# A change to a kernel

A Trainium2 kernel in raw Bass. Each change is traced through the code before it is run; then its result is given, and at the end why.

## The inputs

From the reference program:

~~~python
kernel_name = 'mk_macaron_d1_jaxref_r4_d4a4eb'
~~~

The reference program's inputs, by name, type and shape:

~~~text
L0_attn_x: float32 [2, 2048, 256]
L0_attn_norm_w: float32 [256]
L0_attn_W_in: float32 [1024, 256]
L0_attn_conv_w: float32 [512, 1, 4]
L0_attn_conv_b: float32 [512]
L0_attn_W_dt: float32 [512, 512]
L0_attn_b_dt: float32 [512]
L0_attn_W_B: float32 [16, 512]
L0_attn_W_C: float32 [16, 512]
L0_attn_A_log: float32 [512, 16]
L0_attn_D_param: float32 [512]
L0_attn_W_out: float32 [256, 512]
L0_attn_residual_scale: float32 []
L0_ffn_w1: float32 [1024, 256]
L0_ffn_b1: float32 [1024]
L0_ffn_w2: float32 [256, 1024]
L0_ffn_b2: float32 [256]
~~~

## The kernel

This version passes the check below. Parts that the changes do not touch are left out, as marked.

~~~python
from contextlib import ExitStack
import concourse.bass as bass
from concourse import mybir
F32 = mybir.dt.float32
ALU = mybir.AluOpType
ACT = mybir.ActivationFunctionType
P = 128
B, L, D = 2, 2048, 256
E = 512
N = 16
H = 1024
TAPS = 4
KD, KE, KH = D // P, E // P, H // P
TT = 256
TILES = L // TT
G = B * TT // P
COLS = B * TT
S = 10
W = S + 1
ROWS = KE * B * N
CB = 12
CT = CB * S
BLOCKS = -(-L // S)
PAIRS_BODY = 12
BODY = 2 * CB
TURNS = BLOCKS // BODY
TAIL = -(-(BLOCKS - TURNS * BODY) // 2) * 2
CHUNKS = 2 * TURNS + -(-TAIL // CB)
LP = ((CHUNKS + 1) * CB + 1) * S + 8
HALF = CT // 2
SPLIT = G // 2
DT_MID, DT_HALF = (0.1 + 0.001) / 2, (0.1 - 0.001) / 2
A_HALF = 5.0
DTA_HALF = 8.0
SHARP = 0.5
CLAMP = 20.0
BUFS = 2
FIRST = 1
def prime(nc, sems, bufs=()):
# ... lines 40 to 46 left out
    def __init__(self, eng, sem, per, turn):
        self.eng, self.sem, self.base, self.n, self.per = eng, sem, turn * per + FIRST, 0, per
# ... lines 49 to 55 left out
def hold(eng, settled, sem, value):
    if not isinstance(value, int):
        value = eng.to_reg(value)
        eng.wait_ge(*settled)
    eng.wait_ge(sem, value)
class FfnWeights:
    def __init__(self, nc, ctx, dram, tag):
        def sb(name, shape):
            return ctx.enter_context(nc.sbuf_tensor(f"{tag}_{name}", shape, F32))
        def sem(name):
            return ctx.enter_context(nc.semaphore(f"{tag}_{name}"))
        self.dram = dram
# ... lines 68 to 73 left out
        self.ident = sb("ident", [P, P])
        self.ones = sb("ones", [P, P])
        self.mhalf = sb("mhalf", [P, G])
# ... lines 77 to 84 left out
        self.filled = sem("w_filled")
# ... lines 86 to 125 left out
class RowNorm:
    STEPS = 3 * G + 1 - G
    def __init__(self, nc, ctx, tag, eps, mhalf, consts):
        self.st = ctx.enter_context(nc.sbuf_tensor(f"{tag}_st", [P, G, 6], F32))
        self.mv = ctx.enter_context(nc.sbuf_tensor(f"{tag}_mv", [P, G, 2], F32))
        self.ve = ctx.enter_context(nc.sbuf_tensor(f"{tag}_ve", [P, G], F32))
        self.rs = ctx.enter_context(nc.sbuf_tensor(f"{tag}_rs", [P, G], F32))
        self.var_ready = ctx.enter_context(nc.semaphore(f"{tag}_var_ready"))
        self.rstd_ready = ctx.enter_context(nc.semaphore(f"{tag}_rstd_ready"))
        self.eps, self.mhalf, self.consts = eps, mhalf, consts
# ... lines 136 to 151 left out
class Ffn:
    DVE_STEPS = 2 * G
    def __init__(self, nc, ctx, tag, w, psT, psM, psO):
        def sb(name, shape):
            return ctx.enter_context(nc.sbuf_tensor(f"{tag}_{name}", shape, F32))
        def sem(name):
            return ctx.enter_context(nc.semaphore(f"{tag}_{name}"))
# ... lines 159 to 163 left out
        self.norm = RowNorm(nc, ctx, f"{tag}_ln", 1e-5, w.mhalf[:], w.consts)
# ... lines 165 to 230 left out
def pre_stage(nc, dram):
    with ExitStack() as ctx:
        def sb(name, shape):
            return ctx.enter_context(nc.sbuf_tensor(name, shape, F32))
        def sem(name):
            return ctx.enter_context(nc.semaphore(name))
        psT = ctx.enter_context(nc.psum_tensor("p_psT", [P, KD, COLS], F32))
        psM = ctx.enter_context(nc.psum_tensor("p_psM", [P, 2, COLS], F32))
        psB = ctx.enter_context(nc.psum_tensor("p_psB", [P, 2, COLS], F32))
        psO = ctx.enter_context(nc.psum_tensor("p_psO", [P, G, D], F32))
# ... lines 241 to 256 left out
        sq = sb("sq", [P, G, D])
        ss = sb("ss", [P, G])
# ... lines 259 to 296 left out
        u_ready = sem("u_ready")
# ... lines 298 to 301 left out
        DVE_B = 2 * G + G + (TAPS - 1) * KE + 1
        ACT_B = 2
        NP = 2 * KE + KE + 1
# ... lines 305 to 345 left out
                    sp.dma_start(dram["bc"][:, :, steps(i)],
                                 bcs[:].rearrange("p (b t) -> p b t", b=B)).then_inc(bc_out, 16)
# ... lines 348 to 360 left out
            def _(pool):
                w.on_pool(pool)
                def body(i, ahead):
                    ln2.on_pool(pool, i)
                    pool.wait_ge(ms_ready, i + 1)
                    pool.tensor_tensor(rr[:], v2[:], w.mhalf[:], ALU.pow).then_inc(rms_ready, 1)
                    if ahead == 2:
                        ffn.norm.on_pool(pool, i + 2)
                ffn.norm.on_pool(pool, 0)
                ffn.norm.on_pool(pool, 1)
                with pool.Fori(0, TILES - 2) as i:
                    body(i, 2)
                body(TILES - 2, 1)
                body(TILES - 1, 0)
# ... lines 375 to 559 left out
def scan_stage(nc, dram):
    with ExitStack() as ctx:
        def sb(name, shape):
            return ctx.enter_context(nc.sbuf_tensor(name, shape, F32))
        def sem(name):
            return ctx.enter_context(nc.semaphore(name))
        decay = sb("decay", [P, 2, CB, ROWS * W])
        dtc = sb("dtc", [P, 2, KE * B, CT])
        uc = [sb(f"uc{h}", [P, KE * B, HALF]) for h in range(2)]
        bc = [sb(f"bc{q}", [P, 2, B * N, S]) for q in range(3)]
        inp = sb("inp", [P, ROWS, W])
        h = sb("h", [P, ROWS, W])
        hc = sb("hc", [P, 2, ROWS, 2 * S])
        yc = sb("yc", [P, 2, KE * B, CT])
        a16 = sb("a16", [P, KE * N])
        ones = sb("sc_ones", [P, P])
        ident = sb("sc_ident", [P, P])
        sq = sb("sc_sq", [P, B, KE * N])
        ss = sb("sc_ss", [P, B])
        qs = sb("qs", [P, B])
        rc = sb("rc", [P, B])
        mhalf = sb("mhalf", [P, B])
        u0 = sb("u0", [P, KE * B, 2])
        b0 = sb("b0", [P, B, N, 2])
        psQ = ctx.enter_context(nc.psum_tensor("psQ", [P, 512], F32))
        psY = ctx.enter_context(nc.psum_tensor("psY", [P, 2, 512], F32))
        s_in = sem("s_in")
        dt_in = [sem(f"dt_in{q}") for q in range(2)]
        u_in = [sem(f"u_in{q}") for q in range(2)]
        bc_in = [sem(f"bc_in{q}") for q in range(3)]
        blk_out = sem("blk_out")
        consts = sem("s_consts")
        filled = sem("s_filled")
        zeroed = sem("s_zeroed")
        a_steps = sem("a_steps")
        tanh_done = sem("tanh_done")
        decay_ready = sem("decay_ready")
        inp_ready = sem("inp_ready")
        carry_ready = sem("carry_ready")
        h_ready = sem("h_ready")
        sq_ready = sem("sq_ready")
        sum_ready = sem("sum_ready")
        sum_copied = sem("sum_copied")
        norm_ready = sem("norm_ready")
        hc_ready = sem("hc_ready")
        y_summed = sem("y_summed")
        y_copied = sem("y_copied")
        y_out = [sem(f"y_out{q}") for q in range(2)]
        prime(nc, [inp_ready, hc_ready, carry_ready, sum_copied, *y_out], [y_copied, y_summed])
        def rows(ap):
            return ap.rearrange("p (c b n) e -> p c b n e", c=KE, b=B)
        drow = decay[:].rearrange("p q k (c b n e) -> p q k c b n e", c=KE, b=B, e=W)
        NCH = KE * N
        cut = [round(q * NCH / CB) for q in range(CB + 1)]
        with nc.Block() as block:
            @block.sync
            def _(sp):
# ... lines 617 to 621 left out
                def relayout(c):
                    for q in range(2):
                        for b in range(B):
                            sp.dma_start(
                                dram["blk"][bass.ds(c * CB, CB), q, b, :, :].rearrange("k n t -> n k t"),
                                dram["bc"][q * N:(q + 1) * N, b, bass.ds(c * CT + 1 - q, CT)]
                                .rearrange("n (k t) -> n k t", t=S)).then_inc(blk_out, 16)
                def load_dt(c, q):
                    sp.dma_start(dtc[:, q], dram["dt"][:, :, bass.ds(c * CT + 1, CT)]).then_inc(dt_in[q], 16)
                def load_u(c, half):
                    sp.dma_start(uc[half][:], dram["u"][:, :, bass.ds(c * CT + 1 + half * HALF, HALF)]
                                 ).then_inc(u_in[half], 16)
                def load_bc(j, q):
                    sp.dma_start(bc[q][:], dram["blk"][bass.ds(j, 1)].rearrange("o q b n t -> o (q b n t)")
                                 .broadcast_to([P, 2 * B * N * S])).then_inc(bc_in[q], 16)
                def store_y(c, q, pairs, copied):
                    hold(sp, (s_in, 64), y_copied, BUFS + copied)
                    sp.dma_start(dram["y"][:, :, bass.ds(c * CT, pairs * 2 * S)],
                                 yc[:, q, :, 0:pairs * 2 * S]).then_inc(y_out[q], 16)
                load_dt(0, 0)
                relayout(0)
                load_u(0, 0)
                sp.wait_ge(blk_out, 64)
                load_bc(0, 0)
                load_bc(1, 1)
                load_dt(1, 1)
                def turn(t, first, slots, tail=False):
                    j0 = t * BODY
                    for s in range(first, slots):
                        c, cs, q = t * 2 + s // CB, s % CB, s // CB % 2
                        more = not tail or s // CB == 0
                        if cs == 0:
                            hold(sp, (s_in, 64), inp_ready, FIRST + c * CB)
                            load_u(c, 1)
                            if more:
                                relayout(c + 1)
                            if not tail:
                                hold(sp, (s_in, 64), tanh_done, c * NCH + NCH)
                                load_dt(c + 2, q)
                        if cs == 6 and more:
                            hold(sp, (s_in, 64), inp_ready, FIRST + c * CB + 6)
                            load_u(c + 1, 0)
                        if not tail or s + 2 < slots:
                            if cs == CB - 2:
                                hold(sp, (s_in, 64), blk_out, c * 64 + 128)
                            hold(sp, (s_in, 64), hc_ready, FIRST + j0 + s)
                            load_bc(j0 + s + 2, (s + 2) % 3)
                        if s == 14 and not tail:
                            store_y(t * 2, 0, PAIRS_BODY // 2, t * PAIRS_BODY + PAIRS_BODY // 2)
                        if s == BODY + 2:
                            store_y(t * 2 + 1, 1, PAIRS_BODY // 2, t * PAIRS_BODY + PAIRS_BODY)
                turn(0, 0, 3)
                with sp.Fori(0, TURNS) as t:
                    turn(t, 3, BODY + 3)
                turn(TURNS, 3, TAIL, tail=True)
                half = PAIRS_BODY // 2
                store_y(TURNS * 2, 0, half, TURNS * PAIRS_BODY + half)
                store_y(TURNS * 2 + 1, 1, TAIL // 2 - half, TURNS * PAIRS_BODY + TAIL // 2)
                for q in range(2):
                    sp.wait_ge(y_out[q], FIRST + 16 * (TURNS + 1))
            @block.gpsimd
            def _(pool):
                pool.memset(ident[:], 0.0).then_inc(filled, 1)
                pool.memset(ones[:], 1.0 / CLAMP ** 2).then_inc(filled, 1)
                pool.memset(mhalf[:], -0.5).then_inc(filled, 1)
                pool.wait_ge(filled, 3)
                pool.affine_select(out=ident[:], in_=ident[:], compare_op=ALU.not_equal, fill=1.0,
                                   base=0, pattern=[[-1, P]], channel_multiplier=1).then_inc(consts, 1)
                with pool.Fori(0, TURNS * BODY + TAIL) as c:
                    pool.wait_ge(sum_copied, FIRST + c + 1)
                    pool.wait_ge(decay_ready, c + 1)
                    pool.wait_ge(carry_ready, FIRST + c)
                    pool.tensor_tensor(rc[:], qs[:], mhalf[:], ALU.pow).then_inc(norm_ready, 1)
            @block.tensor
            def _(pe):
                pe.wait_ge(consts, 1)
                def total(c):
                    pe.wait_ge(sq_ready, c * B + B)
                    pe.wait_ge(sum_copied, FIRST + c)
                    pe.matmul(psQ[:, 0:B], ones[:], ss[:], start=True, stop=True).then_inc(sum_ready, 1)
                def readout(p, pl, n0, n1):
                    if n0 == 0:
                        pe.wait_ge(hc_ready, FIRST + p * 2 + 2)
                        pe.wait_ge(y_copied, p + 1)
                    for n in range(n0, n1):
                        rhs = hc[:, pl % 2].rearrange("p (c n) t -> p c n t", n=N)[:, :, n, :]
                        mm = pe.matmul(psY[:, pl % 2, 0:KE * B * 2 * S], ident[:], rhs,
                                       start=(n == 0), stop=(n == N - 1))
                    if n1 == N:
                        mm.then_inc(y_summed, 1)
                def turn(t, first, slots, tail=False):
                    for s in range(first, slots):
                        if not (tail and s == slots - 1):
                            total(t * BODY + s + 1)
                        if s % 2 == 0 and s > 0:
                            readout(t * 12 + s // 2 - 1, s // 2 - 1, N // 2, N)
                        if s % 2 == 1:
                            last = tail and s == slots - 1
                            readout(t * 12 + s // 2, s // 2, 0, N if last else N // 2)
                total(0)
                turn(0, 0, 1)
                with pe.Fori(0, TURNS) as t:
                    turn(t, 1, BODY + 1)
                turn(TURNS, 1, TAIL, tail=True)
            @block.scalar
            def _(act):
                act.wait_ge(s_in, 64)
                act.activation(a16[:], a16[:], ACT.Tanh, scale=SHARP / (A_HALF + 1e-8)).then_inc(a_steps, 1)
                act.wait_ge(a_steps, 1)
                act.activation(a16[:], a16[:], ACT.Exp, scale=A_HALF / SHARP).then_inc(a_steps, 1)
                act.wait_ge(a_steps, 3)
                def squares(c):
                    act.wait_ge(h_ready, c + 1)
                    for b in range(B):
                        act.activation(sq[:, b, :].rearrange("p (c n) -> p c n", c=KE), rows(h[:])[:, :, b, :, S],
                                       ACT.Square, accum_out=ss[:, b:b + 1]).then_inc(sq_ready, 1)
                def tanhs(c, q, lo, hi, blocks=CB):
                    for m in range(lo, hi):
                        k, n = m // N, m % N
                        act.activation(drow[:, q, 0:blocks, k, :, n, 1:].rearrange("p k b e -> p b k e"),
                                       dtc[:, q, k * B:(k + 1) * B, 0:blocks * S].rearrange("p b (k e) -> p b k e", e=S),
                                       ACT.Tanh, scale=a16[:, m:m + 1]).then_inc(tanh_done, 1)
                def decays(q, k):
                    ap = decay[:, q, k, :].rearrange("p (r e) -> p r e", e=W)[:, :, 1:]
                    act.activation(ap, ap, ACT.Exp, scale=DTA_HALF / SHARP).then_inc(decay_ready, 1)
                def copy_y(t, pl):
                    half, o = pl // 6, pl % 6 * 2 * S
                    if pl % 6 == 0:
                        act.wait_ge(y_out[half], FIRST + t * 16)
                    act.wait_ge(y_summed, BUFS + t * PAIRS_BODY + pl + 1)
                    act.activation(yc[:, half, :, o:o + 2 * S],
                                   psY[:, pl % 2, 0:KE * B * 2 * S].rearrange("p (c t) -> p c t", t=2 * S),
                                   ACT.Copy).then_inc(y_copied, 1)
                squares(0)
                act.wait_ge(dt_in[0], 16)
                tanhs(0, 0, 0, NCH)
                act.wait_ge(tanh_done, NCH)
                decays(0, 0)
                def turn(t, first, slots, tail=False):
                    for s in range(first, slots):
                        c, cs, q = t * 2 + s // CB, s % CB, s // CB % 2
                        more = not tail or s // CB == 0
                        if not (tail and s == slots - 1):
                            squares(t * BODY + s + 1)
                        if cs < CB - 1 and not (tail and s == slots - 1):
                            decays(q, cs + 1)
                        if s % 2 == 1 and s >= 3:
                            copy_y(t, s // 2 - 1)
                        if cs == 0 and more:
                            act.wait_ge(dt_in[1 - q], (t + s // BODY) * 16 + 16 + q * 16)
                            act.wait_ge(h_ready, c * CB + 1)
                        if more:
                            tanhs(c + 1, 1 - q, cut[cs], cut[cs + 1], TAIL - CB if tail else CB)
                        if cs == CB - 1:
                            act.wait_ge(tanh_done, c * NCH + 2 * NCH)
                            decays(1 - q, 0)
                turn(0, 0, 2)
                with act.Fori(0, TURNS) as t:
                    turn(t, 2, BODY + 2)
                turn(TURNS, 2, TAIL, tail=True)
                copy_y(TURNS, TAIL // 2 - 1)
            @block.vector
            def _(dve):
                dve.memset(decay[:, 0].rearrange("p k (r e) -> p k r e", e=W)[:, :, :, 0], 0.0).then_inc(zeroed, 1)
                dve.memset(decay[:, 1].rearrange("p k (r e) -> p k r e", e=W)[:, :, :, 0], 0.0).then_inc(zeroed, 1)
                dve.wait_ge(a_steps, 2)
                dve.tensor_scalar(a16[:], a16[:], -SHARP / (DTA_HALF + 1e-8), None, ALU.mult).then_inc(a_steps, 1)
                dve.wait_ge(zeroed, 2)
                dve.wait_ge(filled, 3)
                dve.wait_ge(s_in, 64)
                dve.tensor_tensor(
                    h[:, :, S].rearrange("p (c b n) -> p c b n", c=KE, b=B),
                    u0[:, :, 0].rearrange("p (c b) -> p c b", b=B).unsqueeze(3).broadcast_to([P, KE, B, N]),
                    b0[:, :, :, 0].unsqueeze(1).broadcast_to([P, KE, B, N]),
                    ALU.mult).then_inc(h_ready, 1)
                def copy_sum(c):
                    dve.wait_ge(sum_ready, c + 1)
                    dve.tensor_scalar(qs[:], psQ[:, 0:B], 1.0, None, ALU.max).then_inc(sum_copied, 1)
                def inputs(k, q):
                    half, o = k // 6, k % 6 * S
                    dve.tensor_tensor(
                        inp[:, :, 1:].rearrange("p (c n) e -> p c n e", c=KE * B),
                        uc[half][:, :, o:o + S].unsqueeze(2).broadcast_to([P, KE * B, N, S]),
                        bc[q][:, 0].unsqueeze(1).broadcast_to([P, KE, B * N, S]),
                        ALU.mult).then_inc(inp_ready, 1)
                def scan(k, q, j):
                    dve.wait_ge(norm_ready, j + 1)
                    dve.tensor_tensor(rows(inp[:])[:, :, :, :, 0], rows(h[:])[:, :, :, :, S],
                                      rc[:].unsqueeze(1).unsqueeze(3).broadcast_to([P, KE, B, N]),
                                      ALU.mult).then_inc(carry_ready, 1)
                    dve.wait_ge(carry_ready, FIRST + j + 1)
                    dve.tensor_tensor_scan(h[:].rearrange("p r e -> p (r e)"),
                                           decay[:, q, k, :], inp[:].rearrange("p r e -> p (r e)"),
                                           0.0, ALU.mult, ALU.add).then_inc(h_ready, 1)
                copy_sum(0)
                dve.wait_ge(u_in[0], 16)
                dve.wait_ge(bc_in[0], 16)
                inputs(0, 0)
                def turn(t, slots):
                    for s in range(slots):
                        j, c, cs, q = t * BODY + s, t * 2 + s // CB, s % CB, s // CB
                        last = slots == TAIL and s == slots - 1
                        scan(cs, q, j)
                        dve.wait_ge(h_ready, j + 2)
                        pl = s // 2
                        if s % 2 == 0:
                            dve.wait_ge(y_summed, t * PAIRS_BODY + pl + 1)
                        dve.tensor_tensor(
                            hc[:, pl % 2, :, s % 2 * S:(s % 2 + 1) * S].rearrange("p (c r) e -> p c r e", c=KE),
                            h[:, :, 0:S].rearrange("p (c r) e -> p c r e", c=KE),
                            bc[s % 3][:, 1].unsqueeze(1).broadcast_to([P, KE, B * N, S]),
                            ALU.mult).then_inc(hc_ready, 1)
                        if last:
                            continue
                        copy_sum(j + 1)
                        k = (cs + 1) % CB
                        if k == 0:
                            dve.wait_ge(u_in[0], c * 16 + 32)
                        if k == 6:
                            dve.wait_ge(u_in[1], c * 16 + 16)
                        r, turns = (s + 1) % 3, t * 8 + (s + 1) // 3 + 1
                        dve.wait_ge(bc_in[r], turns * 16)
                        inputs(k, r)
                with dve.Fori(0, TURNS) as t:
                    turn(t, BODY)
                turn(TURNS, TAIL)
def post_stage(nc, dram, out):
    with ExitStack() as ctx:
        def sb(name, shape):
            return ctx.enter_context(nc.sbuf_tensor(name, shape, F32))
        def sem(name):
            return ctx.enter_context(nc.semaphore(name))
        psT = ctx.enter_context(nc.psum_tensor("q_psT", [P, KD, COLS], F32))
        psM = ctx.enter_context(nc.psum_tensor("q_psM", [P, 2, COLS], F32))
        psX = ctx.enter_context(nc.psum_tensor("q_psX", [P, G, D], F32))
        psO = ctx.enter_context(nc.psum_tensor("q_psO", [P, G, D], F32))
# ... lines 858 to 916 left out
            def _(pool):
                w.on_pool(pool)
                with pool.Fori(0, TILES) as i:
                    ffn.norm.on_pool(pool, i)
            @block.tensor
            def _(pe):
                pe.wait_ge(q_loaded, 48)
                def project(i):
                    pe.wait_ge(gated, FIRST + i + 1)
                    pe.wait_ge(x2_ready, FIRST + i)
                    for g in range(G):
                        for k in range(KE):
                            mm = pe.matmul(psX[:, g, :], ys[:, k, g * P:(g + 1) * P], wout[:, k, :],
                                           start=(k == 0), stop=(k == KE - 1))
                    mm.then_inc(out_done, 1)
                def body(i, ahead):
                    ffn.pe_in(pe, i)
                    ffn.pe_up(pe, i)
                    if ahead:
                        project(i + 1)
                    ffn.pe_down(pe, i)
                project(0)
                w.on_pe(pe, w2abs, psO[:, 0, :])
                pe.wait_ge(w.signs, 2)
                pe.wait_ge(w.ready, 3)
                with pe.Fori(0, TILES - 1) as i:
                    body(i, True)
                body(TILES - 1, False)
            @block.scalar
            def _(act):
                act.wait_ge(q_loaded, 48)
                act.activation(rscale[:], rscale[:], ACT.Exp, scale=-1.0).then_inc(scale_steps, 1)
                w.on_act(act, w1n, w2abs)
                act.wait_ge(w.ready, 3)
                with act.Fori(0, TILES) as i:
                    ffn.act_in(act, i)
                    ffn.act_up(act, i)
# ... lines 954 to 980 left out
                def body(i, ahead):
                    if ahead:
                        gate(i + 1)
                        residual(i + 1)
                    dve.wait_ge(stored, FIRST + i * 32)
                    ffn.dve_out(dve, res, i)
                    if ahead:
                        dve.wait_ge(ffn.dst_ready, FIRST + i + 1)
                        ffn.dve_keep(dve, x2, i + 1)
# ... lines 990 to 996 left out
def build(nc, dram, out):
    def scratch(name, shape):
        return nc.dram_tensor(f"scratch_{name}", shape, F32, kind="Internal").ap()
    dram = dict(dram)
# ... lines 1001 to 1011 left out
def kernel(L0_attn_x, L0_attn_norm_w, L0_attn_W_in, L0_attn_conv_w, L0_attn_conv_b, L0_attn_W_dt, L0_attn_b_dt,
# ... lines 1013 to 1033 left out
    arrays, dram = {}, {}
    for name, x in ins.items():
        x = np.ascontiguousarray(x)
        arrays[f"in_{name}"] = x
        dram[name] = nc.dram_tensor(f"in_{name}", x.shape, mybir.dt.from_np(x.dtype), kind="ExternalInput").ap()
    out = nc.dram_tensor("out_y", (B, L, D), F32, kind="ExternalOutput").ap()
# ... lines 1040 to 1043 left out
~~~

## The check

Each version is built for the chip and then run in the instruction-level simulator with its race detector on. The run must end, and the outputs must be finite and agree with the reference within bounds. A version can fail by a data race, a semaphore race, a deadlock, NaN or inf, wrong values, a read of memory that it has not written, or a refusal by the build. The simulator fills memory that was never written with NaN and refuses most reads of bytes that still belong to an earlier tile. The race detector takes semaphore waits and drains, with what follows from them, as order. Queue order serves between TensorE's matmuls and transposes, except in the row-tile case below; on another engine it does not order a compute instruction's write after an earlier compute instruction's read, whatever the distance. It also counts as data races, when nothing orders them, two engines on one PSUM bank and 32-partition quadrant, reads included; two matmuls from different row tiles of one tiling mode into one bank and quadrant; and two Pool instructions in which different Q7 cores both read or both write the same 16 partitions, the cores being counted from each operand's start partition. A wait on an engine's compute instruction covers its earlier compute instructions. Most reads of SBUF or PSUM bytes last written under another tensor's name are refused, padding included.

## Change 1, to the kernel above

~~~diff
--- before.py
+++ after.py
@@ -557,36 +557,45 @@
                     body(i, 2)
                 body(TILES - 2, 1)
                 body(TILES - 1, 0)
+NB = BLOCKS
+UNITS = NB * B
+PAIRS = -(-NB // 2)
+NCH = KE * N
+HB = CB // 2
+HALVES = -(-NB // HB)
+RING = 4
 def scan_stage(nc, dram):
     with ExitStack() as ctx:
         def sb(name, shape):
             return ctx.enter_context(nc.sbuf_tensor(name, shape, F32))
         def sem(name):
             return ctx.enter_context(nc.semaphore(name))
-        decay = sb("decay", [P, 2, CB, ROWS * W])
+        decay = sb("decay", [P, 2, CB, B, NCH * W])
         dtc = sb("dtc", [P, 2, KE * B, CT])
         uc = [sb(f"uc{h}", [P, KE * B, HALF]) for h in range(2)]
-        bc = [sb(f"bc{q}", [P, 2, B * N, S]) for q in range(3)]
-        inp = sb("inp", [P, ROWS, W])
-        h = sb("h", [P, ROWS, W])
+        bc = [sb(f"bc{q}", [P, 2, B, N, S]) for q in range(RING)]
+        h = sb("h", [P, 2, B, NCH, W])
         hc = sb("hc", [P, 2, ROWS, 2 * S])
         yc = sb("yc", [P, 2, KE * B, CT])
-        a16 = sb("a16", [P, KE * N])
+        a16 = sb("a16", [P, NCH])
         ones = sb("sc_ones", [P, P])
         ident = sb("sc_ident", [P, P])
-        sq = sb("sc_sq", [P, B, KE * N])
+        sq = sb("sc_sq", [P, B, NCH])
         ss = sb("sc_ss", [P, B])
+        nq = sb("nq", [P, B])
         qs = sb("qs", [P, B])
         rc = sb("rc", [P, B])
-        mhalf = sb("mhalf", [P, B])
+        mhalf = sb("mhalf", [P, 1])
         u0 = sb("u0", [P, KE * B, 2])
         b0 = sb("b0", [P, B, N, 2])
+        psI = ctx.enter_context(nc.psum_tensor("psI", [P, 1024], F32))
+        psU = ctx.enter_context(nc.psum_tensor("psU", [P, 2, 512], F32))
         psQ = ctx.enter_context(nc.psum_tensor("psQ", [P, 512], F32))
         psY = ctx.enter_context(nc.psum_tensor("psY", [P, 2, 512], F32))
         s_in = sem("s_in")
         dt_in = [sem(f"dt_in{q}") for q in range(2)]
         u_in = [sem(f"u_in{q}") for q in range(2)]
-        bc_in = [sem(f"bc_in{q}") for q in range(3)]
+        bc_in = [sem(f"bc_in{q}") for q in range(RING)]
         blk_out = sem("blk_out")
         consts = sem("s_consts")
         filled = sem("s_filled")
@@ -594,23 +603,25 @@
         a_steps = sem("a_steps")
         tanh_done = sem("tanh_done")
         decay_ready = sem("decay_ready")
+        u_ready = sem("u_moved")
         inp_ready = sem("inp_ready")
         carry_ready = sem("carry_ready")
         h_ready = sem("h_ready")
         sq_ready = sem("sq_ready")
         sum_ready = sem("sum_ready")
-        sum_copied = sem("sum_copied")
+        q_copied = sem("q_copied")
+        q_held = sem("q_held")
         norm_ready = sem("norm_ready")
         hc_ready = sem("hc_ready")
         y_summed = sem("y_summed")
         y_copied = sem("y_copied")
         y_out = [sem(f"y_out{q}") for q in range(2)]
-        prime(nc, [inp_ready, hc_ready, carry_ready, sum_copied, *y_out], [y_copied, y_summed])
-        def rows(ap):
-            return ap.rearrange("p (c b n) e -> p c b n e", c=KE, b=B)
-        drow = decay[:].rearrange("p q k (c b n e) -> p q k c b n e", c=KE, b=B, e=W)
-        NCH = KE * N
-        cut = [round(q * NCH / CB) for q in range(CB + 1)]
+        nc.all_engine_barrier()
+        inp = psI[:, 0:NCH * W].rearrange("p (r e) -> p r e", e=W)
+        def state(m):
+            return h[:, (m // B) % 2, m % B]
+        def blocks_of(c):
+            return min(CB, NB - c * CB)
         with nc.Block() as block:
             @block.sync
             def _(sp):
@@ -623,62 +634,54 @@
                     for q in range(2):
                         for b in range(B):
                             sp.dma_start(
-                                dram["blk"][bass.ds(c * CB, CB), q, b, :, :].rearrange("k n t -> n k t"),
-                                dram["bc"][q * N:(q + 1) * N, b, bass.ds(c * CT + 1 - q, CT)]
+                                dram["blk"][c * CB:(c + 1) * CB, q, b, :, :].rearrange("k n t -> n k t"),
+                                dram["bc"][q * N:(q + 1) * N, b, c * CT + 1 - q:c * CT + 1 - q + CT]
                                 .rearrange("n (k t) -> n k t", t=S)).then_inc(blk_out, 16)
-                def load_dt(c, q):
-                    sp.dma_start(dtc[:, q], dram["dt"][:, :, bass.ds(c * CT + 1, CT)]).then_inc(dt_in[q], 16)
-                def load_u(c, half):
-                    sp.dma_start(uc[half][:], dram["u"][:, :, bass.ds(c * CT + 1 + half * HALF, HALF)]
-                                 ).then_inc(u_in[half], 16)
-                def load_bc(j, q):
-                    sp.dma_start(bc[q][:], dram["blk"][bass.ds(j, 1)].rearrange("o q b n t -> o (q b n t)")
-                                 .broadcast_to([P, 2 * B * N * S])).then_inc(bc_in[q], 16)
-                def store_y(c, q, pairs, copied):
-                    hold(sp, (s_in, 64), y_copied, BUFS + copied)
-                    sp.dma_start(dram["y"][:, :, bass.ds(c * CT, pairs * 2 * S)],
-                                 yc[:, q, :, 0:pairs * 2 * S]).then_inc(y_out[q], 16)
-                load_dt(0, 0)
+                def load_dt(c):
+                    sp.dma_start(dtc[:, c % 2], dram["dt"][:, :, c * CT + 1:c * CT + 1 + CT]
+                                 ).then_inc(dt_in[c % 2], 16)
+                def load_u(g):
+                    sp.dma_start(uc[g % 2][:], dram["u"][:, :, g * HALF + 1:g * HALF + 1 + HALF]
+                                 ).then_inc(u_in[g % 2], 16)
+                def load_bc(j):
+                    sp.dma_start(bc[j % RING][:], dram["blk"][j:j + 1].rearrange("o q b n t -> o (q b n t)")
+                                 .broadcast_to([P, 2 * B * N * S])).then_inc(bc_in[j % RING], 16)
+                def store_y(c, pairs):
+                    sp.wait_ge(y_copied, c * HB + pairs)
+                    sp.dma_start(dram["y"][:, :, c * CT:c * CT + pairs * 2 * S],
+                                 yc[:, c % 2, :, 0:pairs * 2 * S]).then_inc(y_out[c % 2], 16)
+                load_dt(0)
                 relayout(0)
-                load_u(0, 0)
+                load_u(0)
+                load_u(1)
+                load_dt(1)
                 sp.wait_ge(blk_out, 64)
-                load_bc(0, 0)
-                load_bc(1, 1)
-                load_dt(1, 1)
-                def turn(t, first, slots, tail=False):
-                    j0 = t * BODY
-                    for s in range(first, slots):
-                        c, cs, q = t * 2 + s // CB, s % CB, s // CB % 2
-                        more = not tail or s // CB == 0
-                        if cs == 0:
-                            hold(sp, (s_in, 64), inp_ready, FIRST + c * CB)
-                            load_u(c, 1)
-                            if more:
-                                relayout(c + 1)
-                            if not tail:
-                                hold(sp, (s_in, 64), tanh_done, c * NCH + NCH)
-                                load_dt(c + 2, q)
-                        if cs == 6 and more:
-                            hold(sp, (s_in, 64), inp_ready, FIRST + c * CB + 6)
-                            load_u(c + 1, 0)
-                        if not tail or s + 2 < slots:
-                            if cs == CB - 2:
-                                hold(sp, (s_in, 64), blk_out, c * 64 + 128)
-                            hold(sp, (s_in, 64), hc_ready, FIRST + j0 + s)
-                            load_bc(j0 + s + 2, (s + 2) % 3)
-                        if s == 14 and not tail:
-                            store_y(t * 2, 0, PAIRS_BODY // 2, t * PAIRS_BODY + PAIRS_BODY // 2)
-                        if s == BODY + 2:
-                            store_y(t * 2 + 1, 1, PAIRS_BODY // 2, t * PAIRS_BODY + PAIRS_BODY)
-                turn(0, 0, 3)
-                with sp.Fori(0, TURNS) as t:
-                    turn(t, 3, BODY + 3)
-                turn(TURNS, 3, TAIL, tail=True)
-                half = PAIRS_BODY // 2
-                store_y(TURNS * 2, 0, half, TURNS * PAIRS_BODY + half)
-                store_y(TURNS * 2 + 1, 1, TAIL // 2 - half, TURNS * PAIRS_BODY + TAIL // 2)
+                for j in range(RING - 1):
+                    load_bc(j)
+                relayout(1)
+                for j in range(NB):
+                    c, k = j // CB, j % CB
+                    if k == 1 and c + 2 < CHUNKS:
+                        sp.wait_ge(tanh_done, (c + 1) * NCH)
+                        load_dt(c + 2)
+                        relayout(c + 2)
+                    if k % HB == 1 and j // HB + 2 < HALVES:
+                        sp.wait_ge(u_ready, j // HB + 1)
+                        load_u(j // HB + 2)
+                    if j + RING - 1 < NB:
+                        if (j + RING - 1) % CB == 0:
+                            sp.wait_ge(blk_out, ((j + RING - 1) // CB + 1) * 64)
+                        if j > 0:
+                            sp.wait_ge(hc_ready, j * B)
+                        load_bc(j + RING - 1)
+                    if k == 2 and c > 0:
+                        store_y(c - 1, HB)
+                last = (PAIRS - 1) // HB
+                if (NB - 1) % CB < 2:
+                    store_y(last - 1, HB)
+                store_y(last, PAIRS - last * HB)
                 for q in range(2):
-                    sp.wait_ge(y_out[q], FIRST + 16 * (TURNS + 1))
+                    sp.wait_ge(y_out[q], 16 * (last // 2 + (q <= last % 2)))
             @block.gpsimd
             def _(pool):
                 pool.memset(ident[:], 0.0).then_inc(filled, 1)
@@ -687,42 +690,65 @@
                 pool.wait_ge(filled, 3)
                 pool.affine_select(out=ident[:], in_=ident[:], compare_op=ALU.not_equal, fill=1.0,
                                    base=0, pattern=[[-1, P]], channel_multiplier=1).then_inc(consts, 1)
-                with pool.Fori(0, TURNS * BODY + TAIL) as c:
-                    pool.wait_ge(sum_copied, FIRST + c + 1)
-                    pool.wait_ge(decay_ready, c + 1)
-                    pool.wait_ge(carry_ready, FIRST + c)
-                    pool.tensor_tensor(rc[:], qs[:], mhalf[:], ALU.pow).then_inc(norm_ready, 1)
+                def norm(m):
+                    b = m % B
+                    pool.wait_ge(q_copied, m + 1)
+                    pool.tensor_scalar(qs[:, b:b + 1], nq[:, b:b + 1], 3.0e38, 1.0, ALU.min,
+                                       ALU.max).then_inc(q_held, 1)
+                    if m >= B:
+                        pool.wait_ge(carry_ready, m - B + 1)
+                    pool.wait_ge(q_held, m + 1)
+                    pool.tensor_tensor(rc[:, b:b + 1], qs[:, b:b + 1], mhalf[:], ALU.pow).then_inc(norm_ready, 1)
+                def read(m):
+                    j, b = m // B, m % B
+                    pl = j // 2
+                    pool.wait_ge(h_ready, m + B + 1)
+                    if b == 0 and j % 2 == 0 and pl >= 2:
+                        pool.wait_ge(y_summed, pl - 1)
+                    pool.tensor_tensor(
+                        hc[:, pl % 2, :, j % 2 * S:(j % 2 + 1) * S]
+                        .rearrange("p (c b n) e -> p c b n e", c=KE, b=B)[:, :, b],
+                        state(m)[:, :, 0:S].rearrange("p (c n) e -> p c n e", c=KE),
+                        bc[j % RING][:, 1, b].unsqueeze(1).broadcast_to([P, KE, N, S]),
+                        ALU.mult).then_inc(hc_ready, 1)
+                for m in range(B):
+                    norm(m)
+                for m in range(UNITS):
+                    read(m)
+                    if m + B < UNITS:
+                        norm(m + B)
             @block.tensor
             def _(pe):
                 pe.wait_ge(consts, 1)
-                def total(c):
-                    pe.wait_ge(sq_ready, c * B + B)
-                    pe.wait_ge(sum_copied, FIRST + c)
-                    pe.matmul(psQ[:, 0:B], ones[:], ss[:], start=True, stop=True).then_inc(sum_ready, 1)
-                def readout(p, pl, n0, n1):
+                def total(m):
+                    b = m % B
+                    pe.wait_ge(sq_ready, m + 1)
+                    if m >= 1:
+                        pe.wait_ge(q_copied, m)
+                    pe.matmul(psQ[:, b:b + 1], ones[:], ss[:, b:b + 1], start=True, stop=True).then_inc(sum_ready, 1)
+                def readout(p, n0, n1):
                     if n0 == 0:
-                        pe.wait_ge(hc_ready, FIRST + p * 2 + 2)
-                        pe.wait_ge(y_copied, p + 1)
+                        pe.wait_ge(hc_ready, min((p + 1) * 2 * B, UNITS))
+                        if p >= 2:
+                            pe.wait_ge(y_copied, p - 1)
+                    wide = 2 * S if 2 * p + 1 < NB else S
                     for n in range(n0, n1):
-                        rhs = hc[:, pl % 2].rearrange("p (c n) t -> p c n t", n=N)[:, :, n, :]
-                        mm = pe.matmul(psY[:, pl % 2, 0:KE * B * 2 * S], ident[:], rhs,
+                        rhs = hc[:, p % 2].rearrange("p (c n) t -> p c n t", n=N)[:, :, n, 0:wide]
+                        mm = pe.matmul(psY[:, p % 2, 0:KE * B * wide], ident[:], rhs,
                                        start=(n == 0), stop=(n == N - 1))
                     if n1 == N:
                         mm.then_inc(y_summed, 1)
-                def turn(t, first, slots, tail=False):
-                    for s in range(first, slots):
-                        if not (tail and s == slots - 1):
-                            total(t * BODY + s + 1)
-                        if s % 2 == 0 and s > 0:
-                            readout(t * 12 + s // 2 - 1, s // 2 - 1, N // 2, N)
-                        if s % 2 == 1:
-                            last = tail and s == slots - 1
-                            readout(t * 12 + s // 2, s // 2, 0, N if last else N // 2)
-                total(0)
-                turn(0, 0, 1)
-                with pe.Fori(0, TURNS) as t:
-                    turn(t, 1, BODY + 1)
-                turn(TURNS, 1, TAIL, tail=True)
+                for m in range(B):
+                    total(m)
+                for m in range(UNITS):
+                    if m + B < UNITS:
+                        total(m + B)
+                    p, quarter = (m - 4) // 4, m % 4
+                    if p >= 0:
+                        readout(p, quarter * 4, quarter * 4 + 4)
+                for p in range((UNITS - 4) // 4, PAIRS):
+                    n0 = (UNITS % 4) * 4 if p == (UNITS - 4) // 4 else 0
+                    readout(p, n0, N)
             @block.scalar
             def _(act):
                 act.wait_ge(s_in, 64)
@@ -730,121 +756,125 @@
                 act.wait_ge(a_steps, 1)
                 act.activation(a16[:], a16[:], ACT.Exp, scale=A_HALF / SHARP).then_inc(a_steps, 1)
                 act.wait_ge(a_steps, 3)
-                def squares(c):
-                    act.wait_ge(h_ready, c + 1)
-                    for b in range(B):
-                        act.activation(sq[:, b, :].rearrange("p (c n) -> p c n", c=KE), rows(h[:])[:, :, b, :, S],
-                                       ACT.Square, accum_out=ss[:, b:b + 1]).then_inc(sq_ready, 1)
-                def tanhs(c, q, lo, hi, blocks=CB):
-                    for m in range(lo, hi):
-                        k, n = m // N, m % N
-                        act.activation(drow[:, q, 0:blocks, k, :, n, 1:].rearrange("p k b e -> p b k e"),
-                                       dtc[:, q, k * B:(k + 1) * B, 0:blocks * S].rearrange("p b (k e) -> p b k e", e=S),
-                                       ACT.Tanh, scale=a16[:, m:m + 1]).then_inc(tanh_done, 1)
-                def decays(q, k):
-                    ap = decay[:, q, k, :].rearrange("p (r e) -> p r e", e=W)[:, :, 1:]
+                def squares(m):
+                    b = m % B
+                    act.wait_ge(h_ready, m + 1)
+                    if m >= B:
+                        act.wait_ge(sum_ready, m - B + 1)
+                    act.activation(sq[:, b, :], state(m - B)[:, :, S], ACT.Square,
+                                   accum_out=ss[:, b:b + 1]).then_inc(sq_ready, 1)
+                def copy_q(m):
+                    b = m % B
+                    act.wait_ge(sum_ready, m + 1)
+                    if m >= B:
+                        act.wait_ge(q_held, m - B + 1)
+                    act.activation(nq[:, b:b + 1], psQ[:, b:b + 1], ACT.Copy).then_inc(q_copied, 1)
+                def tanhs(c, lo, hi):
+                    nb = blocks_of(c)
+                    for r in range(lo, hi):
+                        k, n = r // N, r % N
+                        act.activation(
+                            decay[:, c % 2, 0:nb].rearrange("p k b (c n e) -> p k b c n e", c=KE, n=N)
+                            [:, :, :, k, n, 1:],
+                            dtc[:, c % 2, k * B:(k + 1) * B, 0:nb * S].rearrange("p b (k e) -> p k b e", e=S),
+                            ACT.Tanh, scale=a16[:, r:r + 1]).then_inc(tanh_done, 1)
+                def decays(m):
+                    j, b = m // B, m % B
+                    if j % CB == 0 and b == 0:
+                        act.wait_ge(tanh_done, (j // CB + 1) * NCH)
+                    ap = decay[:, j // CB % 2, j % CB, b].rearrange("p (r e) -> p r e", e=W)[:, :, 1:]
                     act.activation(ap, ap, ACT.Exp, scale=DTA_HALF / SHARP).then_inc(decay_ready, 1)
-                def copy_y(t, pl):
-                    half, o = pl // 6, pl % 6 * 2 * S
-                    if pl % 6 == 0:
-                        act.wait_ge(y_out[half], FIRST + t * 16)
-                    act.wait_ge(y_summed, BUFS + t * PAIRS_BODY + pl + 1)
-                    act.activation(yc[:, half, :, o:o + 2 * S],
-                                   psY[:, pl % 2, 0:KE * B * 2 * S].rearrange("p (c t) -> p c t", t=2 * S),
+                def move_u(g):
+                    act.wait_ge(u_in[g % 2], 16 * (g // 2 + 1))
+                    if g >= 2:
+                        act.wait_ge(inp_ready, (g - 1) * HB * B)
+                    act.activation(psU[:, g % 2, 0:KE * B * HALF].rearrange("p (a t) -> p a t", t=HALF),
+                                   uc[g % 2][:], ACT.Copy).then_inc(u_ready, 1)
+                def copy_y(p):
+                    wide = 2 * S if 2 * p + 1 < NB else S
+                    c, o = p // HB, p % HB * 2 * S
+                    if p % HB == 0 and c >= 2:
+                        act.wait_ge(y_out[c % 2], 16 * (c // 2))
+                    act.wait_ge(y_summed, p + 1)
+                    act.activation(yc[:, c % 2, :, o:o + wide],
+                                   psY[:, p % 2, 0:KE * B * wide].rearrange("p (c t) -> p c t", t=wide),
                                    ACT.Copy).then_inc(y_copied, 1)
-                squares(0)
+                for m in range(B):
+                    squares(m)
+                move_u(0)
+                move_u(1)
+                for m in range(B):
+                    copy_q(m)
                 act.wait_ge(dt_in[0], 16)
-                tanhs(0, 0, 0, NCH)
-                act.wait_ge(tanh_done, NCH)
-                decays(0, 0)
-                def turn(t, first, slots, tail=False):
-                    for s in range(first, slots):
-                        c, cs, q = t * 2 + s // CB, s % CB, s // CB % 2
-                        more = not tail or s // CB == 0
-                        if not (tail and s == slots - 1):
-                            squares(t * BODY + s + 1)
-                        if cs < CB - 1 and not (tail and s == slots - 1):
-                            decays(q, cs + 1)
-                        if s % 2 == 1 and s >= 3:
-                            copy_y(t, s // 2 - 1)
-                        if cs == 0 and more:
-                            act.wait_ge(dt_in[1 - q], (t + s // BODY) * 16 + 16 + q * 16)
-                            act.wait_ge(h_ready, c * CB + 1)
-                        if more:
-                            tanhs(c + 1, 1 - q, cut[cs], cut[cs + 1], TAIL - CB if tail else CB)
-                        if cs == CB - 1:
-                            act.wait_ge(tanh_done, c * NCH + 2 * NCH)
-                            decays(1 - q, 0)
-                turn(0, 0, 2)
-                with act.Fori(0, TURNS) as t:
-                    turn(t, 2, BODY + 2)
-                turn(TURNS, 2, TAIL, tail=True)
-                copy_y(TURNS, TAIL // 2 - 1)
+                tanhs(0, 0, NCH)
+                for m in range(B):
+                    decays(m)
+                cut = [round(q * NCH / (CB * B)) for q in range(CB * B + 1)]
+                for m in range(UNITS):
+                    j, b = m // B, m % B
+                    c, slot = j // CB, m % (CB * B)
+                    if m + B < UNITS:
+                        squares(m + B)
+                        decays(m + B) if (j + 1) % CB else None
+                        copy_q(m + B)
+                    if slot == 0 and c + 1 < -(-NB // CB):
+                        act.wait_ge(dt_in[(c + 1) % 2], 16 * ((c + 1) // 2 + 1))
+                    if c + 1 < -(-NB // CB):
+                        tanhs(c + 1, cut[slot], cut[slot + 1])
+                    if m + B < UNITS and (j + 1) % CB == 0 and b == B - 1:
+                        decays(m + 1)
+                        decays(m + B)
+                    if m % (HB * B) == 2 and m // (HB * B) >= 1 and m // (HB * B) + 1 < HALVES:
+                        move_u(m // (HB * B) + 1)
+                    if m % 4 == 1 and m >= 9:
+                        copy_y((m - 9) // 4)
+                for p in range((UNITS - 1 - 9) // 4 + 1, PAIRS):
+                    copy_y(p)
             @block.vector
             def _(dve):
-                dve.memset(decay[:, 0].rearrange("p k (r e) -> p k r e", e=W)[:, :, :, 0], 0.0).then_inc(zeroed, 1)
-                dve.memset(decay[:, 1].rearrange("p k (r e) -> p k r e", e=W)[:, :, :, 0], 0.0).then_inc(zeroed, 1)
+                for q in range(2):
+                    dve.memset(decay[:, q].rearrange("p k b (r e) -> p (k b r) e", e=W)[:, :, 0],
+                               0.0).then_inc(zeroed, 1)
                 dve.wait_ge(a_steps, 2)
                 dve.tensor_scalar(a16[:], a16[:], -SHARP / (DTA_HALF + 1e-8), None, ALU.mult).then_inc(a_steps, 1)
+                dve.wait_ge(s_in, 64)
+                for b in range(B):
+                    dve.tensor_tensor(
+                        state(b - B)[:, :, S].rearrange("p (c n) -> p c n", c=KE),
+                        u0[:, :, 0].rearrange("p (c b) -> p b c", b=B)[:, b].unsqueeze(2).broadcast_to([P, KE, N]),
+                        b0[:, b, :, 0].unsqueeze(1).broadcast_to([P, KE, N]),
+                        ALU.mult).then_inc(h_ready, 1)
                 dve.wait_ge(zeroed, 2)
-                dve.wait_ge(filled, 3)
-                dve.wait_ge(s_in, 64)
-                dve.tensor_tensor(
-                    h[:, :, S].rearrange("p (c b n) -> p c b n", c=KE, b=B),
-                    u0[:, :, 0].rearrange("p (c b) -> p c b", b=B).unsqueeze(3).broadcast_to([P, KE, B, N]),
-                    b0[:, :, :, 0].unsqueeze(1).broadcast_to([P, KE, B, N]),
-                    ALU.mult).then_inc(h_ready, 1)
-                def copy_sum(c):
-                    dve.wait_ge(sum_ready, c + 1)
-                    dve.tensor_scalar(qs[:], psQ[:, 0:B], 1.0, None, ALU.max).then_inc(sum_copied, 1)
-                def inputs(k, q):
-                    half, o = k // 6, k % 6 * S
+                def inputs(m):
+                    j, b = m // B, m % B
+                    g, o = j // HB, j % HB * S
+                    if j % HB == 0 and b == 0:
+                        dve.wait_ge(u_ready, g + 1)
+                    if b == 0:
+                        dve.wait_ge(bc_in[j % RING], 16 * (j // RING + 1))
+                    if m >= 1:
+                        dve.wait_ge(h_ready, m + B)
                     dve.tensor_tensor(
-                        inp[:, :, 1:].rearrange("p (c n) e -> p c n e", c=KE * B),
-                        uc[half][:, :, o:o + S].unsqueeze(2).broadcast_to([P, KE * B, N, S]),
-                        bc[q][:, 0].unsqueeze(1).broadcast_to([P, KE, B * N, S]),
+                        inp[:, :, 1:].rearrange("p (c n) e -> p c n e", c=KE),
+                        psU[:, g % 2, 0:KE * B * HALF].rearrange("p (c b t) -> p b c t", b=B, t=HALF)
+                        [:, b, :, o:o + S].unsqueeze(2).broadcast_to([P, KE, N, S]),
+                        bc[j % RING][:, 0, b].unsqueeze(1).broadcast_to([P, KE, N, S]),
                         ALU.mult).then_inc(inp_ready, 1)
-                def scan(k, q, j):
-                    dve.wait_ge(norm_ready, j + 1)
-                    dve.tensor_tensor(rows(inp[:])[:, :, :, :, 0], rows(h[:])[:, :, :, :, S],
-                                      rc[:].unsqueeze(1).unsqueeze(3).broadcast_to([P, KE, B, N]),
+                def scan(m):
+                    j, b = m // B, m % B
+                    dve.wait_ge(norm_ready, m + 1)
+                    dve.tensor_scalar(inp[:, :, 0], state(m - B)[:, :, S], rc[:, b:b + 1], None,
                                       ALU.mult).then_inc(carry_ready, 1)
-                    dve.wait_ge(carry_ready, FIRST + j + 1)
-                    dve.tensor_tensor_scan(h[:].rearrange("p r e -> p (r e)"),
-                                           decay[:, q, k, :], inp[:].rearrange("p r e -> p (r e)"),
-                                           0.0, ALU.mult, ALU.add).then_inc(h_ready, 1)
-                copy_sum(0)
-                dve.wait_ge(u_in[0], 16)
-                dve.wait_ge(bc_in[0], 16)
-                inputs(0, 0)
-                def turn(t, slots):
-                    for s in range(slots):
-                        j, c, cs, q = t * BODY + s, t * 2 + s // CB, s % CB, s // CB
-                        last = slots == TAIL and s == slots - 1
-                        scan(cs, q, j)
-                        dve.wait_ge(h_ready, j + 2)
-                        pl = s // 2
-                        if s % 2 == 0:
-                            dve.wait_ge(y_summed, t * PAIRS_BODY + pl + 1)
-                        dve.tensor_tensor(
-                            hc[:, pl % 2, :, s % 2 * S:(s % 2 + 1) * S].rearrange("p (c r) e -> p c r e", c=KE),
-                            h[:, :, 0:S].rearrange("p (c r) e -> p c r e", c=KE),
-                            bc[s % 3][:, 1].unsqueeze(1).broadcast_to([P, KE, B * N, S]),
-                            ALU.mult).then_inc(hc_ready, 1)
-                        if last:
-                            continue
-                        copy_sum(j + 1)
-                        k = (cs + 1) % CB
-                        if k == 0:
-                            dve.wait_ge(u_in[0], c * 16 + 32)
-                        if k == 6:
-                            dve.wait_ge(u_in[1], c * 16 + 16)
-                        r, turns = (s + 1) % 3, t * 8 + (s + 1) // 3 + 1
-                        dve.wait_ge(bc_in[r], turns * 16)
-                        inputs(k, r)
-                with dve.Fori(0, TURNS) as t:
-                    turn(t, BODY)
-                turn(TURNS, TAIL)
+                    dve.wait_ge(inp_ready, m + 1)
+                    dve.wait_ge(decay_ready, m + 1)
+                    if m >= 2 * B:
+                        dve.wait_ge(hc_ready, m - 2 * B + 1)
+                    dve.wait_ge(carry_ready, m + 1)
+                    dve.tensor_tensor_scan(state(m).rearrange("p r e -> p (r e)"), decay[:, j // CB % 2, j % CB, b],
+                                           psI[:, 0:NCH * W], 0.0, ALU.mult, ALU.add).then_inc(h_ready, 1)
+                for m in range(UNITS):
+                    inputs(m)
+                    scan(m)
 def post_stage(nc, dram, out):
     with ExitStack() as ctx:
         def sb(name, shape):
~~~

### Trace

1. The diff, hunk by hunk.
- Module names NB=205, UNITS=410, PAIRS=103, NCH=64, HB=6, HALVES=35, RING=4 are added.
- Buffers: decay is laid out per batch, `bc` gets 4 slots, `h` two parities, `nq` is new, and mhalf is [P,1]. PSUM gains psI and psU.
- Semaphores: `u_moved`, q_copied and q_held are new, and prime is replaced by a barrier.
- SP: the loops are unrolled; relayout runs two chunks ahead, and load_dt, load_u, load_bc and store_y are re-timed.
- Pool: norm per unit, plus the C product into hc.
- PE: totals per unit and quarter readouts. ACT: squares, copy_q, tanhs, decays, move_u, copy_y.
- DVE: inputs into PSUM, then carry and scan per unit.

2. Space. SBUF per partition: decay 135168, dtc 7680, uc 3840, bc 10240, h 11264, hc 20480, yc 7680, and small buffers about 2150. That is about 198500 bytes, well under 208 KiB. PSUM: psI 2 banks, psU 2, psQ 1, psY 2, so 7 of 8.

3. Operands. `inputs` reads psU (PSUM) and bc (SBUF); the scan reads decay (SBUF) and psI (PSUM). The Trainium skill's PSUM page allows a VectorE instruction one PSUM tensor input, and each has one. Pool touches only nq, qs, rc, mhalf, h, bc, hc, ident and ones, all SBUF.

4. PSUM banks. psI is used by DVE alone. Does ACT write a psU bank that DVE reads? move_u(2) waits `inp_ready` >= 12, so units 0..11 have finished with bank 0; DVE enters group 2 only after u_ready >= 3. For psQ, total(m) waits q_copied >= m and copy_q(m) waits sum_ready >= m+1, so PE and ACT alternate. For psY, readout(p) waits y_copied >= p-1 and copy_y(p) waits y_summed >= p+1. All closed.

5. DVE recurrence. h_ready is 2 after the initial states, and scan(m) brings it to m+3. inputs(1) waits 3, which is scan(0), so psI is free. scan(4) overwrites state(0): hc_ready >= 1 covers read(0), and norm_ready >= 5 comes through q_copied, sum_ready and squares(4), which covers ACT's earlier read in squares(2). state(-2) has indices parity 1, batch 0, and its column S is written before squares(0). In scan(m), inp_ready, decay_ready, and carry_ready all >= m+1 cover its inputs.

6. Pool. Could qs[b] be overwritten before the pow of m-2 has read it? The wait on q_copied m+1 follows squares(m), scan(m-2) and norm_ready m-1, so pow(m-2) is complete. rc[b] is held by carry_ready m-1, nq[b] by q_held m-1. hc slot 0 at m=8 (pair 2) waits y_summed >= 1, so pair 0 has been consumed.

7. ACT and decay. At m=24, squares(26) waits h_ready 27, meaning scan(24) is done, before tanhs(2) overwrites decay slot 0. At m=23, decays(24) waits tanh_done 128. The last chunk has nb=1; m=407 gives decays 408 and 409. No unit is skipped.

8. Deadlock. Readout(p) starts at PE step 4p+4 and needs copy_y(p-2) from ACT step 4p+1. copy_y(p) at ACT step 4p+9 needs PE step 4p+7. Pool's read(4pl) needs readout(pl-2), finished at PE step 4pl-1, which needs total(4pl+1) and so only scan(4pl-1). Each dependency points backwards.

9. Output tail. last=17. For p=102 `wide`=10, so the 20-column store also carries chunk 15's old columns for times 2050..2059, past L=2048. They were written earlier under yc, so they are neither NaN nor inside the L output times. Final y_out waits are 144 for each parity, matching nine stores each.

10. SP rings. load_bc(4) waits hc_ready >= 2, so both units of block 0 are read, and DVE's earlier inputs are covered through h_ready. load_dt(2) waits tanh_done 64; load_u(2) waits u_ready 1. Each of these semaphores has at most one load in flight when its wait is judged.

11. Does blk_out have the same protection? Each relayout issues four DMAs, adding 64. The opening is `relayout(0)`, `sp.wait_ge(blk_out, 64)`, three load_bc, `relayout(1)`. At j=0 load_bc(3) has (3)%12 != 0, so no blk_out wait occurs. At j=1, k==1, SP waits `tanh_done` >= 64, then issues load_dt(2) and `relayout(2)`. tanh_done depends on dt_in[0] and ACT, not on relayout(1). Only at j=9 does `(j + RING - 1) % CB == 0` wait blk_out >= 128.

12. At that wait, SP has issued 192 worth of increments: 64 from relayout(0), 64 from relayout(1), 64 from relayout(2). Value 128 can be made of relayout(0) plus any mixture of relayout(1) and (2). Is issue order on SP enough? The Trainium skill's DMA page says that completion is not FIFO per issuing engine, and that two in-flight DMAs sharing a semaphore can satisfy a wait before the earlier one has landed. No other wait orders relayout(1) before relayout(2).

13. Compare the removed code: relayout(c+1) at cs==0, then a blk_out wait at cs==10 for exactly everything issued, before the next relayout. The new code recurs with the fault: at j=21, wait 192 with 256 issued. Only after the last relayout (17, issued at j=181) does the j=201 wait of 1152 equal the issued total.

14. Consequence: load_bc(12) reads blk[12], written by relayout(1), with no sound order; that is a DRAM race behind the same cause. The direct description is a wait which different increments can meet.

15. Weighing: geometry, banks, recurrence and deadlock checks closed. The blk_out mixture exists in the program structure from relayout(2) and the 128 wait onward, whatever the timing usually is. The forecast is a semaphore race on blk_out; a data race on blk is the second candidate.

Verdict before the run: it fails with a semaphore race (chance of passing: 7 in 100).

### Result

The version passed the check. It also gave the right result on a Trainium2 chip.

## Why change 1 passed

A near version failed with a data race:

~~~text
RaceCondition: Single-core race (core 0)
WRITE(psI) without proper synchronization with prior op READ(psI) which is DVE instruction #526, but this WRITE is only synchronized with DVE instructions through #525.
Prior Instruction I-12501 : DVE TensorScalarPtr wait:S[carry_ready]>=1 out=[dt.float32@h_set:[[2816, 128], [1, 704]]] in=[dt.float32@decay_set:[[33792, 128], [1, 704]], 0, dt.float32@psI_set:[[1024, 128], [1, 704]]] op0=AluOpType.mult reverse0=False op1=AluOpType.add reverse1=False apply_transpose=False is_tensor_scalar_addr=False is_scalar_tensor_tensor=True is_tensor_tensor_scan=True negate_second_output=False  update:S[h_ready]++1
[cut]
~~~

From that version to this one:

~~~diff
--- before.py
+++ after.py
@@ -853,4 +853,6 @@
                     if b == 0:
                         dve.wait_ge(bc_in[j % RING], 16 * (j // RING + 1))
+                    if m >= 1:
+                        dve.wait_ge(h_ready, m + B)
                     dve.tensor_tensor(
                         inp[:, :, 1:].rearrange("p (c n) e -> p c n e", c=KE),
~~~

The easiest place to break is psI, which has one buffer for all units. `inputs` writes `inp[:, :, 1:]` while the previous unit's scan may still be reading `psI[:, 0:NCH * W]`. `dve.wait_ge(h_ready, m + B)` closes it: two initial states plus scans 0 to m-1 make exactly m + 2.

The near version lacks only this wait. Its message names a `TensorScalarPtr` scan as the prior reader of psI, and a write synchronized only through #525. The writer is not printed; it is likely the next unit's `inputs`. The rule comes from the check text: on an engine other than TensorE, queue order does not order a compute instruction's write after an earlier compute instruction's read. Without the added wait, the last DVE wait before `inputs(m)` that bears on psI is `carry_ready` >= m, which covers the carry write just ahead of scan(m-1) but not that scan; the norm chain of unit m-1 reaches only scan(m-3).

blk_out also holds. Before the 128 wait at j=9, SP has passed `hc_ready` >= 16, so blocks 0 to 7 are consumed and load_bc(7) has landed. It was issued after relayout(1) and relayout(2). Its slowest dimension is 128, so by the DMA page it uses 16 engines, and each strongly ordered increment follows every earlier write of that engine. All 192 increments are therefore in before the wait. That the detector reasons this way is likely, not printed.

The trace in hindsight. Step 12 is false where it lets the 128 wait be met by "any mixture of relayout(1) and (2)". It counted what had been issued, but never asked what earlier SP waits prove. At j=8 `sp.wait_ge(hc_ready, j * B)` demands 16, hence block 7's `bc_in` wait, hence load_bc(7), issued at j=4 behind both relayouts. The DMA page's example of completion that is not FIFO concerns a later DMA on fewer engines; the same passage gives the strongly ordered write that closes a 16-engine one. Its warning about a shared semaphore applies while both DMAs are in flight, and here neither relayout still is when the wait is reached.

Step 13's recurrence falls likewise: at j=21 the earlier `hc_ready` >= 40 covers load_bc(19), issued at j=16 after relayout(3) at j=13. Step 14's DRAM race on blk falls with it, so the passing version has neither fault. Step 5 did close the psI hazard with the correct h_ready count.

To carry over. When several DMAs share a semaphore and a wait asks for less than was issued, check whether earlier waits already prove that a later 16-engine DMA from the same queue landed. When a buffer is reused between VectorE instructions, count the wait that puts the write after the previous read.
